# A change to a kernel

A Trainium2 kernel in raw Bass. Each change is traced through the code before it is run; then its result is given, and at the end why.

## The inputs

The reference program's inputs, by name, type and shape:

~~~text
x: float32 [2048, 128]
adj: int32 [2048, 2048]
L0_gnn_W: float32 [128, 128]
L0_gnn_b_W: float32 [128]
L0_gnn_a_vec: float32 [256]
L0_gnn_b_a: float32 [1]
L0_ffn_Wr: float32 [128, 64]
L0_ffn_br: float32 [64]
L0_ffn_W1: float32 [64, 128, 256]
L0_ffn_b1: float32 [64, 256]
L0_ffn_W2: float32 [64, 256, 128]
L0_ffn_b2: float32 [64, 128]
~~~

## The kernel

This version passes the check below. Parts that the changes do not touch are left out, as marked.

~~~python
from contextlib import ExitStack
import concourse.bass as bass
from concourse import mybir
def build(nc, x, adj, weights, biases, w1, b1, w2, b2, out):
    F32, BF16, I32, U32 = mybir.dt.float32, mybir.dt.bfloat16, mybir.dt.int32, mybir.dt.uint32
    ALU, ACT = mybir.AluOpType, mybir.ActivationFunctionType
    AX = mybir.AxisListType
    P = 128
    N, D = x.shape
    T = N // P
    E = b2.shape[0]
    HID = w2.shape[2] * P
    HB = HID // P
    TOPK = 2
    GRP = 4
    START = [0, 4, 8, 10, 12, 14, 15, T]
    NG = len(START) - 1
    SIZE = [START[q + 1] - START[q] for q in range(NG)]
    SLOT = [0, GRP, 0, 2, GRP, GRP + 2, GRP + 3]
    COUNTED = 2
    LAST = [START[q + 1] - 1 for q in range(NG)]
    PLACED = [(0, 0, 9), (0, 1, 10), (0, 2, 11), (0, 3, 11), (1, 4, 13), (1, 5, 13), (1, 6, 13), (1, 7, 15), (2, 8, 15), (2, 9, 15)]
    EARLY = 3
    NORMED = [(5 + 2 * i, 2 * i) for i in range(5)]
    LNS = [(t, t + 2) for t in range(0, T - 2, 2)] + [(T - 2, T - 1), (T - 1, T)]
    CB = 4
    ROW = D + 2
    ID_COL, GATE_COL = D, D + 1
    NB = TOPK * N // P + 1
    NG2 = (NB + 1) // 2
    STRIDE = N + 2
    DUMP = TOPK * N
    PAIRS = NB + E - 1
    UH, UY, UG = 4, 2, 8
    UW, RING, LATE = 4, 48, 4
    PACK = 4
    WORDS = -(-PAIRS // PACK)
    TAB = PACK * WORDS
    assert TOPK * E == P and TAB <= P and NB <= 64 and E <= 64
    EPS = 1e-5
    SLOPE = 0.2
    PENALTY = 2.0 ** 53
    HIGHEST = 3.0e38
    MAGIC = 1.5 * 2.0 ** 23
    ROUND = (P - 1) / (2.0 * P)
    AHEAD = 3
    ctx = ExitStack()
    with ctx:
        def sb(name, shape, dt=F32):
            return ctx.enter_context(nc.sbuf_tensor(name, shape, dt))
        def sem(name):
            return ctx.enter_context(nc.semaphore(name))
        table = nc.dram_tensor("table", (E * STRIDE + TOPK * P, ROW), I32, kind="Internal").ap()
        result = nc.dram_tensor("result", (DUMP + E + TOPK * P, D), F32, kind="Internal").ap()
        HEAD = 8
        arena = sb("arena", [P, HEAD * HID + 12 * N + 2 * T])
        def carver(at):
            def carve(width, *dims):
                view = arena[:, at[0]:at[0] + width]
                at[0] += width
                return view
            return carve
# ... lines 63 to 95 left out
        rows_in = sb("rows_in", [P, NG2, 2, ROW])
        rows_out = rows_in[:, 0:T, :, :]
        x2T = sb("x2T", [P, GRP * P])
        a2rep, bwrep, a2w = (x2T[:, k * P:(k + 1) * P] for k in range(3))
        ident = sb("ident", [P, P])
        before = sb("before", [P, P], BF16)
# ... lines 102 to 107 left out
        before_f, upto_f, upto_h = (sb(f"{k}_f", [E + 1, E]) for k in ("before", "upto", "upto_half"))
# ... lines 109 to 116 left out
        padrow = sb("padrow", [P, 1 + TOPK, ROW])
        first_row = sb("first_row", [E, 1])
        pad_at = sb("pad_at", [E, 1], I32)
        sidx = sb("sidx", [P, 1])
        halves = sb("halves", [E, 1])
        turn_e = sb("turn_e", [E, 1])
        edge = sb("edge", [E + 1, 1])
        mark = sb("mark", [E, 3])
        frac = sb("frac", [E, 1])
        num = sb("num", [E, 3])
        r_lo, r_hi, r_blk = (sb(f"r_{k}", [E + 1, TAB]) for k in ("lo", "hi", "blk"))
        r_slot, r_hot = (sb(f"r_{k}", [E, TAB]) for k in ("slot", "hot"))
        b1_s = sb("b1_s", [E, HID])
        pidx_i = sb("pidx_i", [P, 1], I32)
        pidx = sb("pidx", [P, 1])
        ids = sb("ids", [P, T, TOPK], I32)
        expo = sb("expo", [P, T])
        wts = sb("wts", [P, 2 * D + E + 4])
        w_s, wt_s, wr_s = wts[:, 0:D], wts[:, D:2 * D + 1], wts[:, 2 * D + 1:2 * D + 1 + E]
        a_s, bw_c = wts[:, 2 * D + 1 + E:2 * D + 3 + E], wts[:, 2 * D + 3 + E:2 * D + 4 + E]
        a_sum = sb("a_sum", [P, 1])
        bss = sb("bss", [P, D + 1 + E])
        hbias, br_s = bss[:, 0:D + 1], bss[:, D + 1:D + 1 + E]
        b2_s = sb("b2_s", [TOPK * E, D])
        st = sb("st", [P, T, 6])
        mv = sb("mv", [P, T, 2])
        ve = sb("ve", [P, T])
        rstd = sb("rstd", [P, T])
        ve2, rstd2 = ve, rstd
        total = sb("total", [P, T])
        spread = sb("spread", [P, T])
        off = sb("off", [P, D])
        tneg = sb("tneg", [P, T])
        r8 = sb("r8", [P, T])
        c_lo = sb("c_lo", [P, T])
        rinv = sb("rinv", [P, T])
        top8 = sb("top8", [P, GRP, 8])
        idx8 = sb("idx8", [P, GRP, 8], U32)
        idxf = sb("idxf", [P, T, TOPK])
        hot = sb("hot", [P, TOPK, 2 * GRP, E])
        both = sb("both", [P, 2 * GRP, E], BF16)
        cnt = sb("cnt", [P, COUNTED + 1, E], BF16)
        cnt_t = sb("cnt_t", [P, 2, E], BF16)
        rk = sb("rk", [P, TOPK, GRP, E])
        rank = sb("rank", [P, TOPK, GRP])
        pos = sb("pos", [P, T, TOPK], I32)
        gd = sb("gd", [P, T])
        ge = sb("ge", [P, T])
        gs = sb("gs", [P, T])
        gate = sb("gate", [P, TOPK, T])
        nm2 = sb("nm2", [P, T])
        bank = [ctx.enter_context(nc.psum_tensor(f"bank{i}", [P, 512], F32)) for i in range(8)]
        OB, M0, M1 = bank[4:6], bank[6], bank[7]
        LB, RB = [M0] * (NG - 2) + [bank[0], bank[1]], [M1] * (NG - 1) + [bank[2]]
        ends, coded, sides, b1_at = bank[0][0:E, 0:3], bank[4][0:1, 0:2 * WORDS], bank[5], bank[3][:, 0:HB * TAB]
        d_x = [sem(f"d_x{i}") for i in range(4)]
        d_wts = sem("d_wts")
        d_bss = sem("d_bss")
        d_bias = sem("d_bias")
        s_nm = sem("s_nm")
        s_xT3 = sem("s_xT3")
        d_w1 = sem("d_w1")
        d_w2 = sem("d_w2")
        d_late1 = [sem(f"d_late1_{i}") for i in range((E - RING) // LATE)]
        d_late2 = [sem(f"d_late2_{i}") for i in range((E - RING) // LATE)]
        d_adj = [sem(f"d_adj{i}") for i in range(4)]
        d_put = sem("d_put")
        d_tail = sem("d_tail")
        s_set = sem("s_set")
        s_rows = sem("s_rows")
        s_pad = sem("s_pad")
        s_half = sem("s_half")
        s_ids = sem("s_ids")
        s_const = sem("s_const")
        s_pool = sem("s_pool")
        s_prep = sem("s_prep")
        s_stat = sem("s_stat")
        s_rstd = sem("s_rstd")
        s_norm = sem("s_norm")
        s_norm3 = sem("s_norm3")
        s_lift = sem("s_lift")
        s_lifted = sem("s_lifted")
        s_xT = sem("s_xT")
        s_xTs = sem("s_xTs")
        s_wa = sem("s_wa")
        s_was = sem("s_was")
        s_tr = sem("s_tr")
        s_trs = sem("s_trs")
        s_h = sem("s_h")
        s_hs = sem("s_hs")
        s_pen = sem("s_pen")
        s_z = sem("s_z")
        s_s8 = sem("s_s8")
        s_rv = sem("s_rv")
        s_lo = sem("s_lo")
        s_low = sem("s_low")
        s_lk = sem("s_lk")
        s_pt = sem("s_pt")
        s_ea = sem("s_ea")
        s_o = sem("s_o")
        s_ri = sem("s_ri")
        s_x1 = sem("s_x1")
        s_spread = sem("s_spread")
        s_ve2 = sem("s_ve2")
        s_rstd2 = sem("s_rstd2")
        s_row = sem("s_row")
        s_x2t = sem("s_x2t")
        s_x2s = sem("s_x2s")
        s_lgp = sem("s_lgp")
        s_lg = sem("s_lg")
        s_dve = sem("s_dve")
        s_gd = sem("s_gd")
        s_ge = sem("s_ge")
        s_gate = sem("s_gate")
        s_both = sem("s_both")
        s_cnt = sem("s_cnt")
        s_rk = sem("s_rk")
        s_pos = sem("s_pos")
        s_comb = sem("s_comb")
        s_pl = sem("s_pl")
        s_ct = sem("s_ct")
        s_cts = sem("s_cts")
        s_b2 = sem("s_b2")
        s_base = sem("s_base")
        s_tp = sem("s_tp")
        s_tab = sem("s_tab")
        s_edge = sem("s_edge")
        s_num = sem("s_num")
        s_mark = sem("s_mark")
        s_frac = sem("s_frac")
        s_where = sem("s_where")
        s_step = sem("s_step")
        s_b1 = sem("s_b1")
        s_above = sem("s_above")
        s_gidx = sem("s_gidx")
        s_mask = sem("s_mask")
        s_zero = sem("s_zero")
        s_tri = sem("s_tri")
        e_g = [sem(f"e_g{i}") for i in range(UG)]
        e_w = sem("e_w")
        e_xt = sem("e_xt")
        e_xts = sem("e_xts")
        e_h = sem("e_h")
        e_ha = sem("e_ha")
        e_hb = sem("e_hb")
        e_y = sem("e_y")
        e_acc = sem("e_acc")
        e_gated = sem("e_gated")
        e_put = sem("e_put")
        e_last = sem("e_last")
        d_z = [sem(f"d_z{i}") for i in range(6)]
        s_f1 = sem("s_f1")
        s_f2 = sem("s_f2")
        d_out = sem("d_out")
        s_nm2 = sem("s_nm2")
        block = ctx.enter_context(nc.Block())
        def hp(p, b):
            return bank[2 * (p % 2) + b][:, 0:P]
        def yp(p):
            return bank[4 + p % UY][:, 0:D]
        def xp(b):
            return bank[6 + b % 2][:, 0:2 * P]
        def kept(q):
            return slice(SLOT[q], SLOT[q] + SIZE[q])
        def low(t):
            return low_r[:, t % 2, :]
        def load_words(engine, name, k, i0, i1):
            regs = [engine.alloc_register(f"{name}{i}") for i in range(i0, i1)]
            engine.load(regs, words[0:1, k, i0:i1])
            return [engine.snap(r, min_val=0, max_val=64 ** PACK - 1) for r in regs]
        def field(regs, p, most):
            return nc.s_assert_within(regs[p // PACK] // 64 ** (p % PACK) % 64, 0, most,
                                      skip_runtime_bounds_check_because="the table's numbers are in range by construction")
        def block_of(regs, p):
            return field(regs, p, NB - 1)
        def slot_of(regs, p):
            return field(regs, p, RING - 1)
        @block.sync
        def _(sp):
            xt = x.rearrange("(p t) d -> p t d", p=P)
            for c in range(4):
                sp.dma_start(xs[:, 4 * c:4 * c + 4, :], xt[:, 4 * c:4 * c + 4, :]).then_inc(d_x[c], 16)
            for k in range(TOPK):
                sp.dma_start(b2_s[k * E:(k + 1) * E, :], b2).then_inc(d_bias, 16)
            sp.dma_start(b1_s[:, :], b1).then_inc(d_bias, 16)
            for t in range(8, T):
                sp.wait_ge(s_lk, t - 3)
                e0, ne = (t - 8) * (RING // 8), RING // 8
                sp.dma_start(w2s[:, e0:e0 + ne, :, :], w2[:, e0:e0 + ne, :, :]).then_inc(d_w2, 16)
            for c in range(RING // HEAD):
                if c == 1:
                    sp.wait_ge(s_z, T)
                if c == RING // HEAD - 1:
                    sp.wait_ge(s_lk, T - 1)
                e0 = c * HEAD
                sp.dma_start(w1s[:, e0:e0 + HEAD, :], w1[:, e0:e0 + HEAD, :]).then_inc(d_w1, 16)
            for c in range((E - RING) // LATE):
                e0, u0 = RING + c * LATE, c * LATE
                done = NB + u0 + LATE - 1
                sp.wait_ge(e_w, done)
                sp.dma_start(w1s[:, u0:u0 + LATE, :], w1[:, e0:e0 + LATE, :]).then_inc(d_late1[c], 16)
                sp.wait_ge(e_y, done)
                sp.dma_start(w2s[:, u0:u0 + LATE, :, :], w2[:, e0:e0 + LATE, :, :]).then_inc(d_late2[c], 16)
            sp.wait_ge(e_put, 16 * NB)
            zt = result[0:DUMP, :].rearrange("(k p t) d -> p k t d", k=TOPK, p=P)
            for c in range(2):
                sp.dma_start(zl[:, 0, 8 * c:8 * c + 8, :], zt[:, 0, 8 * c:8 * c + 8, :]).then_inc(d_z[c], 16)
            for c in range(4):
                sp.dma_start(zl[:, 1, 4 * c:4 * c + 4, :], zt[:, 1, 4 * c:4 * c + 4, :]).then_inc(d_z[2 + c], 16)
            ot = out.rearrange("(p t) d -> p t d", p=P)
            for c in range(4):
                sp.wait_ge(s_f2, c + 1)
                sp.dma_start(ot[:, 4 * c:4 * c + 4, :], xs[:, 4 * c:4 * c + 4, :]).then_inc(d_out, 16)
            sp.wait_ge(d_out, 64)
        @block.gpsimd
        def _(pool):
            def link(ins, n=[0]):
                n[0] += 1
                ins.then_inc(s_pl, 1)
                pool.wait_ge(s_pl, n[0])
            def load(t):
                if t >= 4:
                    pool.wait_ge(s_pen, t - 3)
                pool.dma_start(adj_r[:, t % 4, :], adj[t * P:(t + 1) * P, :]).then_inc(d_adj[t % 4], 16)
            pool.memset(expo[:, :], -0.5)
            link(pool.memset(ident[:, :], 0.0))
            pool.affine_select(out=ident[:, :], in_=ident[:, :], compare_op=ALU.not_equal, fill=1.0,
                               base=0, pattern=[[-1, P]], channel_multiplier=1).then_inc(s_const, 1)
            pool.memset(h[:, :, D + 1:D + 2], 1.0).then_inc(s_pool, 1)
            link(pool.memset(ones[:, :], 1.0))
            pool.affine_select(out=before[:, :], in_=ones[:, :], compare_op=ALU.is_gt, fill=0.0,
                               base=0, pattern=[[1, P]], channel_multiplier=-1).then_inc(s_pool, 1)
            pool.affine_select(out=upto[:, :], in_=ones[:, :], compare_op=ALU.is_ge, fill=0.0,
                               base=0, pattern=[[1, P]], channel_multiplier=-1).then_inc(s_pool, 1)
            pool.iota(iota_i[:, :], pattern=[[1, P]], base=0, channel_multiplier=0)
            pool.iota(ids[:, :, :], pattern=[[1, T], [N, TOPK]], base=0, channel_multiplier=T)
            link(pool.iota(pidx_i[:, :], pattern=[[1, 1]], base=0, channel_multiplier=1))
            pool.tensor_copy(iota_p[:, :], iota_i[:, :])
            pool.tensor_copy(pidx[:, :], pidx_i[:, :])
            pool.tensor_copy(rows_out[:, :, :, ID_COL], ids[:, :, :])
            pool.memset(cnt[:, 0, :], 0.0).then_inc(s_pool, 1)
            load(0)
            for c in range(4):
                pool.wait_ge(s_stat, c + 1)
                ct = slice(4 * c, 4 * c + 4)
                pool.tensor_tensor(rstd[:, ct], ve[:, ct], expo[:, ct], ALU.pow).then_inc(s_rstd, 1)
                pool.wait_ge(s_rstd, c + 1)
                pool.tensor_tensor(nm2[:, ct], nm2[:, ct], rstd[:, ct], ALU.mult).then_inc(s_nm, 1)
                if c == 0:
                    load(1)
            load(2)
            load(3)
            def rstd_of(i):
                t0, t1 = LNS[i]
                pool.wait_ge(s_spread, t1)
                pool.tensor_scalar(nm2[:, t0:t1], total[:, t0:t1], -1.0 / D, None, ALU.mult)
                pool.tensor_scalar(ve2[:, t0:t1], spread[:, t0:t1], 1.0 / D ** 3, EPS, ALU.mult, ALU.add).then_inc(s_ve2, 1)
                pool.wait_ge(s_ve2, i + 1)
                pool.tensor_tensor(rstd2[:, t0:t1], ve2[:, t0:t1], expo[:, t0:t1], ALU.pow).then_inc(s_rstd2, 1)
                pool.wait_ge(s_rstd2, i + 1)
                pool.tensor_tensor(nm2[:, t0:t1], nm2[:, t0:t1], rstd2[:, t0:t1], ALU.mult).then_inc(s_nm2, 1)
            def counts(q):
                pool.wait_ge(s_both, q + 1)
                b = both[:, kept(q), :]
                acc = cnt[:, q, :]
                for g in range(SIZE[q] - 1):
                    link(pool.tensor_tensor(cnt_t[:, g % 2, :], acc, b[:, g, :], ALU.add))
                    acc = cnt_t[:, g % 2, :]
                pool.tensor_tensor(cnt[:, q + 1, :], acc, b[:, SIZE[q] - 1, :], ALU.add).then_inc(s_cnt, 1)
            def place(q, t):
                pool.wait_ge(s_pos, q + 1)
                for k in range(TOPK):
                    pool.indirect_dma_start(table[:, :], bass.IndirectOffsetOnAxis(pos[:, t, k:k + 1], 0),
                                            rows_out[:, t, k, :].bitcast(I32), None).then_inc(d_put, 16)
            load(4)
            pool.tensor_copy(before_f[0:E, :], before[0:E, 0:E])
            pool.tensor_copy(upto_f[0:E, :], upto[0:E, 0:E])
            pool.tensor_scalar(upto_h[0:E, :], upto[0:E, 0:E], 0.5, None, ALU.mult)
            pool.tensor_scalar(part[:, :], iota_p[0:E, :], -1.0 / P, ROUND, ALU.mult, ALU.add)
            pool.tensor_scalar(first_row[:, :], pidx[0:E, :], float(STRIDE), -0.5, ALU.mult, ALU.add)
            pool.memset(turn_e[:, :], -1.0)
            pool.iota(steps_i[:, 0:TAB], pattern=[[1, TAB]], base=int(MAGIC), channel_multiplier=-1)
            pool.iota(steps_i[:, TAB:TAB + NB], pattern=[[1, NB]], base=int(MAGIC), channel_multiplier=0)
            link(pool.iota(steps_i[:, TAB + NB:TAB + NB + NG2], pattern=[[P, NG2]], base=0, channel_multiplier=1))
            pool.affine_select(out=turn_e[:, :], in_=turn_e[:, :], compare_op=ALU.not_equal, fill=RING - 1.0,
                               base=1 - RING, pattern=[[1, 1]], channel_multiplier=1)
            pool.tensor_copy(steps[:, :], steps_i[:, :]).then_inc(s_tri, 1)
            pool.wait_ge(s_tri, 1)
            for s in range(T):
                for q, t, at in PLACED:
                    if s == at:
                        place(q, t)
                if s + 5 < T:
                    load(s + 5)
                if s >= 4 and s % 2 == 0:
                    rstd_of(s // 2 - 2)
                for q in range(COUNTED):
                    if s == LAST[q] + 5:
                        counts(q)
            rstd_of(6)
            rstd_of(7)
            for t in (10, 11):
                place(3, t)
            rstd_of(8)
            for q in range(4, NG):
                for t in range(START[q], START[q + 1]):
                    place(q, t)
            pool.wait_ge(s_rows, 1)
            pool.wait_ge(s_pad, 1)
            pool.indirect_dma_start(table[:, :], bass.IndirectOffsetOnAxis(pad_at[:, 0:1], 0),
                                    padrow[0:E, 0, :].bitcast(I32), None).then_inc(d_put, 16)
            pool.wait_ge(s_gidx, 1)
            pool.wait_ge(d_tail, 16)
            pool.wait_ge(d_put, 16 * (TOPK * T + 1))
            two_rows = table.rearrange("(r two) w -> r (two w)", two=2)
            for g in range(NG2):
                if g >= UG:
                    pool.wait_ge(e_g[g % UG], 16 * (g // UG))
                if g >= AHEAD:
                    pool.wait_ge(e_xt, g - AHEAD + 1)
                pool.indirect_dma_start(rows_in[:, g, :, :].rearrange("p j w -> p (j w)").bitcast(I32), None, two_rows,
                                        bass.IndirectOffsetOnAxis(gidx[:, g:g + 1], 0)).then_inc(e_g[g % UG], 16)
            pool.wait_ge(s_tab, 1)
            for b in range(NB):
                if b % (2 * UG) == 0 and b < 4 * UG:
                    pool.wait_ge(s_ids, b // (2 * UG) + 1)
                if b == NB - 1:
                    pool.wait_ge(e_last, 1)
                else:
                    pairs_through = pool.value_load(rtab[:, b:b + 1], min_val=1, max_val=PAIRS)
                    pool.wait_ge(e_acc, pairs_through)
                    pool.nop(nofuse=True)
                    pool.tensor_scalar(y_all[:, b, :], y_all[:, b, :], slot_gate[:, b:b + 1], None, ALU.mult).then_inc(e_gated, 1)
                    pool.wait_ge(e_gated, b + 1)
                pool.indirect_dma_start(result[:, :], bass.IndirectOffsetOnAxis(slot_id[:, b:b + 1], 0),
                                        y_all[:, b, :], None).then_inc(e_put, 16)
        @block.scalar
        def _(act):
            act.dma_start(wts[:, :], weights).then_inc(d_wts, 16)
            act.dma_start(bss[:, :], biases.to_broadcast([P, D + 1 + E])).then_inc(d_bss, 16)
            act.wait_ge(d_wts, 16)
            act.activation(a2rep[:, :], a_s[:, 1:2].to_broadcast([P, P]), ACT.Copy)
            act.activation(bwrep[:, :], bw_c[:, 0:1].to_broadcast([P, P]), ACT.Copy)
            act.activation(a_sum[:, :], a_s[:, 0:1], ACT.Identity, bias=a_s[:, 1:2]).then_inc(s_prep, 1)
            def scale(c):
                act.wait_ge(s_nm, c + 1)
                for t in range(4 * c, 4 * c + 4):
                    ins = act.activation(xh[:, t, :], xs[:, t, :], ACT.Identity, bias=nm2[:, t:t + 1], scale=rstd[:, t:t + 1])
                ins.then_inc(s_norm, 1)
            def trow_evac(b):
                act.wait_ge(s_tr, b + 1)
                act.activation(trow[:, 512 * b:512 * b + 512], bank[b][:, :], ACT.Copy, scale=-1.0).then_inc(s_trs, 1)
# ... lines 469 to 484 left out
            def h_evac(c):
                act.wait_ge(s_h, c + 1)
                act.activation(h[:, 2 * c:2 * c + 2, 0:D + 1],
                               bank[4 + c % 4][:, 0:2 * (D + 1)].rearrange("p (t d) -> p t d", t=2), ACT.Copy).then_inc(s_hs, 1)
            def slope(t0, t1):
                act.wait_ge(s_hs, t1 // 2)
                act.activation(s8[:, t0:t1], h[:, t0:t1, D], ACT.Identity, bias=lift[:, 0:1], scale=1.0 - SLOPE).then_inc(s_s8, 1)
# ... lines 492 to 510 left out
            def evac(t):
                for b in range(4):
                    for q in range(NG):
                        if b == 2 and q < EARLY and t == LAST[q] + 3:
                            route_a(q)
                    if t == T - 1 and b == 2:
                        deviation(T - 2)
                    act.wait_ge(s_pt, 4 * t + b + 1)
                    if t >= 2:
                        act.wait_ge(s_o, t - 1)
                    act.activation(pt_r[:, t % 2, CB * b:CB * b + CB, :].rearrange("p c i -> p (c i)"),
                                   bank[b][:, :], ACT.Exp, scale=-1.0).then_inc(s_ea, 1)
            def deviation(t):
                act.wait_ge(s_x1, t + 1)
                if t:
                    act.wait_ge(s_spread, t)
                act.activation(off[:, :], xs[:, t, :], ACT.Square, bias=total[:, t:t + 1], scale=-float(D),
                               accum_out=spread[:, t:t + 1]).then_inc(s_spread, 1)
            def norm(t):
                act.wait_ge(s_nm2, t // 2 + 1 if t < T - 1 else T // 2 + 1)
                act.activation(rows_out[:, t, :, 0:D],
                               xs[:, t, :].rearrange("p (k d) -> p k d", k=1).to_broadcast([P, TOPK, D]),
                               ACT.Identity, bias=nm2[:, t:t + 1], scale=rstd2[:, t:t + 1]).then_inc(s_row, 1)
            def route_a(q):
                act.wait_ge(s_x2t, q + 1)
                n = SIZE[q] * P
                act.activation(x2T[:, 0:n], LB[q][:, 0:n], ACT.Copy).then_inc(s_x2s, 1)
            def route_b(q):
                rows = slice(START[q], START[q + 1])
                act.wait_ge(s_gd, q + 1)
                act.activation(ge[:, rows], gd[:, rows], ACT.Exp).then_inc(s_ge, 1)
            for s in range(T):
                scores(s)
# ... lines 544 to 549 left out
                for at, t in NORMED:
                    if s == at:
                        norm(t)
                        norm(t + 1)
                for q in range(EARLY):
                    if s == LAST[q] + 5:
                        route_b(q)
                if s == T - 1:
# ... lines 558 to 582 left out
            def x_evac(g):
                act.wait_ge(e_xt, g + 1)
                act.activation(xT_all[:, 2 * P * g:2 * P * g + 2 * P].rearrange("p (h j i) -> p h j i", h=2, j=2),
                               xp(g).rearrange("p (j h i) -> p h j i", h=2, j=2), ACT.Copy).then_inc(e_xts, 1)
            def relu(p):
                act.wait_ge(e_h, p + 1)
                act.activation(hT[:, p % UH, 0, :], hp(p, 0), ACT.Relu, bias=b1p[:, 0, p:p + 1]).then_inc(e_ha, 1)
            def fetch(p):
                if RING <= p < E and (p - RING) % LATE == 0:
                    act.wait_ge(d_late1[(p - RING) // LATE], 16)
                if p >= UW:
                    act.wait_ge(e_h, p - UW + 1)
                u = slot_of(slots, p)
                act.activation(w1u[:, p % UW, :], w1s[:, bass.ds(u, 1), :].rearrange("p e h -> p (e h)"), ACT.Copy).then_inc(e_w, 1)
# ... lines 597 to 614 left out
        def _(dve):
            chain = [0]
            def link(ins):
                chain[0] += 1
                ins.then_inc(s_dve, 1)
                dve.wait_ge(s_dve, chain[0])
            def stats(c):
                dve.wait_ge(d_x[c], 16)
                for t in range(4 * c, 4 * c + 4):
                    ins = dve.bn_stats(st[:, t, :], xs[:, t, :])
                link(ins)
                for t in range(4 * c, 4 * c + 4):
                    ins = dve.bn_aggr(mv[:, t, :], st[:, t, :])
                link(ins)
                dve.tensor_scalar(nm2[:, 4 * c:4 * c + 4], mv[:, 4 * c:4 * c + 4, 0], -1.0, None, ALU.mult)
                dve.tensor_scalar(ve[:, 4 * c:4 * c + 4], mv[:, 4 * c:4 * c + 4, 1], EPS, None, ALU.add).then_inc(s_stat, 1)
            def xT_evac(b):
                dve.wait_ge(s_xT, b + 1)
                dve.tensor_copy(xhT[:, 512 * b:512 * b + 512], bank[b][:, :]).then_inc(s_xTs, 1)
# ... lines 634 to 647 left out
            dve.wait_ge(s_set, 1)
            dve.tensor_scalar(sidx[0:P // 2, :], pidx[0:P // 2, :], 2.0, None, ALU.mult)
            dve.tensor_scalar(sidx[P // 2:P, :], pidx[P // 2:P, :], 2.0, 1.0 - P, ALU.mult, ALU.add)
            for into in (r_lo, r_hi, r_blk):
                dve.tensor_copy(into[E:E + 1, :], iota_p[E:E + 1, 0:TAB])
            for k in range(1 + TOPK):
                ins = dve.tensor_scalar(padrow[:, k, ID_COL:ID_COL + 1], pidx[:, :], float(DUMP + (E + (k - 1) * P if k else 0)), None, ALU.add)
            ins.then_inc(s_rows, 1)
            for c in range(4):
                stats(c)
            def penalty(t):
                dve.wait_ge(d_adj[t % 4], 16 * (t // 4 + 1))
                if t >= 2:
                    dve.wait_ge(s_z, t - 1)
                dve.tensor_scalar(pen[:, t % 2, :], adj_r[:, t % 4, :], 0, PENALTY, ALU.is_le, ALU.mult).then_inc(s_pen, 1)
            def scores(t):
                if t == 0:
                    dve.wait_ge(s_trs, 4)
                if t >= 3:
                    dve.wait_ge(s_pt, 4 * (t - 2))
                dve.wait_ge(s_pen, t + 1)
                dve.tensor_tensor_reduce(out=z_r[:, t % 3, :], in0=pen[:, t % 2, :], in1=trow[:, :], scale=1.0,
                                         scalar=HIGHEST, op0=ALU.add, op1=ALU.min, accum_out=tneg[:, t:t + 1]).then_inc(s_z, 1)
            def leaky(t):
                dve.wait_ge(s_low, t + 1)
                z = z_r[:, t % 3, :]
                dve.scalar_tensor_tensor(z, z, tneg[:, t:t + 1], low(t), ALU.subtract, ALU.min).then_inc(s_lk, 1)
            def residual(t):
                dve.wait_ge(s_o, t + 1)
                dve.reciprocal(rinv[:, t:t + 1], OB[t % 2][:, D + 1:D + 2]).then_inc(s_ri, 1)
                dve.wait_ge(s_ri, t + 1)
                if t == 0:
                    dve.wait_ge(s_lifted, 1)
                dve.scalar_tensor_tensor(xs[:, t, :], OB[t % 2][:, 0:D], rinv[:, t:t + 1], xs[:, t, :],
                                         ALU.mult, ALU.add, accum_out=total[:, t:t + 1]).then_inc(s_x1, 1)
            def top2(q):
                n = SIZE[q]
                dve.wait_ge(s_lgp, q + 1)
                for g in range(n):
                    ins = dve.max(top8[:, g, :], LB[q][:, E * g:E * g + E])
                link(ins)
                rows = slice(START[q], START[q + 1])
                dve.tensor_tensor(gd[:, rows], top8[:, 0:n, 1], top8[:, 0:n, 0], ALU.subtract).then_inc(s_gd, 1)
                for g in range(n):
                    ins = dve.max_index(idx8[:, g, :], top8[:, g, :], LB[q][:, E * g:E * g + E])
                ins.then_inc(s_lg, 1)
                dve.wait_ge(s_lg, q + 1)
                link(dve.tensor_copy(idxf[:, rows, :], idx8[:, 0:n, 0:TOPK]))
                if q >= COUNTED:
                    dve.wait_ge(s_cnt, min(q // 2, COUNTED))
                link(dve.tensor_tensor(hot[:, :, kept(q), :],
                                       iota_e[:, :].rearrange("p (k g e) -> p k g e", k=1, g=1).to_broadcast([P, TOPK, n, E]),
                                       idxf[:, rows, :].rearrange("p g (k e) -> p k g e", e=1).to_broadcast([P, TOPK, n, E]), ALU.is_equal))
                dve.tensor_tensor(both[:, kept(q), :], hot[:, 0, kept(q), :], hot[:, 1, kept(q), :], ALU.add).then_inc(s_both, 1)
            def place(q):
                n = SIZE[q]
                rows = slice(START[q], START[q + 1])
                dve.wait_ge(s_ge, q + 1)
                link(dve.tensor_scalar(gs[:, rows], ge[:, rows], 1.0, None, ALU.add))
                link(dve.reciprocal(gate[:, 0, rows], gs[:, rows]))
                dve.tensor_tensor(gate[:, 1, rows], ge[:, rows], gate[:, 0, rows], ALU.mult).then_inc(s_gate, 1)
                dve.wait_ge(s_rk, q + 1)
                link(dve.tensor_tensor(rk[:, :, 0:n, :],
                                       RB[q][:, 0:n * E].rearrange("p (k g e) -> p k g e", k=1, g=n).to_broadcast([P, TOPK, n, E]),
                                       hot[:, :, kept(q), :], ALU.mult))
                link(dve.tensor_reduce(rank[:, :, 0:n], rk[:, :, 0:n, :], AX.X, ALU.add))
                dve.wait_ge(s_gate, q + 1)
                dve.tensor_copy(rows_out[:, rows, :, GATE_COL], gate[:, :, rows].rearrange("p k g -> p g k"))
                dve.scalar_tensor_tensor(pos[:, rows, :].rearrange("p g k -> p k g"), idxf[:, rows, :].rearrange("p g k -> p k g"), float(STRIDE),
                                         rank[:, :, 0:n], ALU.mult, ALU.add).then_inc(s_pos, 1)
            def base(q):
                dve.wait_ge(s_b2, q + 1)
                xq = xs[:, 4 * q:4 * q + 4, :].rearrange("p g d -> p (g d)")
                dve.tensor_tensor(xq, xq, bank[q][:, :], ALU.add).then_inc(s_base, 1)
            xT_evac(0)
            penalty(0)
            dve.wait_ge(s_nm, 4)
            for t in range(12, T):
                ins = dve.tensor_scalar(xh[:, t, :], xs[:, t, :], rstd[:, t:t + 1], nm2[:, t:t + 1], ALU.mult, ALU.add)
            ins.then_inc(s_norm3, 1)
            xT_evac(1)
            xT_evac(2)
            penalty(1)
            dve.wait_ge(s_norm, 3)
            dve.wait_ge(s_norm3, 1)
            for c in range(4):
                xc = xs[:, 4 * c:4 * c + 4, :]
                ins = dve.tensor_tensor(xc, xc, hbias[:, 0:D].rearrange("p (t d) -> p t d", t=1).to_broadcast([P, 4, D]), ALU.add)
            ins.then_inc(s_lifted, 1)
            scores(0)
            for s in range(1, T):
                scores(s)
                if s + 1 < T:
                    penalty(s + 1)
                if s >= 3:
                    residual(s - 3)
                for q in range(EARLY):
                    if s == LAST[q] + 5:
                        top2(q)
                leaky(s - 1)
                for q in range(EARLY):
                    if s == LAST[q] + 5:
                        place(q)
            leaky(T - 1)
            residual(T - 3)
            top2(3)
            residual(T - 2)
            place(3)
            top2(4)
            place(4)
            residual(T - 1)
            top2(5)
            place(5)
            top2(6)
            place(6)
            c_e, side_e, w_e = (num[:, k:k + 1] for k in range(3))
            first_e, last_e, last_g = (mark[:, k:k + 1] for k in range(3))
            dve.wait_ge(s_tri, 1)
            dve.wait_ge(s_rows, 1)
            dve.wait_ge(s_tp, 1)
            dve.tensor_scalar(halves[:, :], M0[0:E, 0:1], 0.5, MAGIC, ALU.mult, ALU.add).then_inc(s_half, 1)
            dve.tensor_scalar(pad_at[:, :], M0[0:E, 0:1], first_row[:, :], None, ALU.add).then_inc(s_pad, 1)
            dve.wait_ge(s_half, 1)
            dve.tensor_scalar(edge[0:E, :], halves[:, :], MAGIC, 2.0 / P, ALU.subtract, ALU.mult).then_inc(s_edge, 1)
            dve.tensor_scalar(c_e, halves[:, :], 2.0, -2.0 * MAGIC, ALU.mult, ALU.add)
            dve.tensor_scalar(side_e, halves[:, :], 2.0, P - 2.0 * MAGIC, ALU.mult, ALU.add)
            dve.tensor_scalar(w_e, halves[:, :], -1.0, MAGIC + STRIDE // 2, ALU.mult, ALU.add).then_inc(s_num, 1)
            dve.wait_ge(s_tp, 2)
            dve.tensor_scalar(mark[:, :], ends, MAGIC, None, ALU.add).then_inc(s_mark, 1)
            dve.wait_ge(s_mark, 1)
            dve.wait_ge(s_num, 1)
            dve.scalar_tensor_tensor(frac[:, :], last_g, MAGIC, ends[:, 2:3], ALU.subtract, ALU.subtract).then_inc(s_frac, 1)
            dve.tensor_scalar(w_later, block_at[:, 0:NG2], last_g, w_e, ALU.is_gt, ALU.mult)
            dve.tensor_scalar(w_here, block_at[:, 0:NG2], last_g, w_e, ALU.is_equal, ALU.mult)
            dve.tensor_scalar(w_done, block_at, last_e, None, ALU.is_ge)
            dve.wait_ge(s_frac, 1)
            dve.tensor_scalar(in_block, part[:, :], frac[:, :], None, ALU.is_le).then_inc(s_where, 1)
            dve.tensor_scalar(r_blk[0:E, :], pair_of, last_e, None, ALU.is_gt)
            dve.tensor_scalar(r_slot[:, :], pair_of, last_e, turn_e[:, :], ALU.is_gt, ALU.mult).then_inc(s_step, 1)
            dve.wait_ge(s_step, 1)
            dve.tensor_scalar(r_lo[0:E, :], pair_of, last_e, side_e, ALU.is_gt, ALU.mult)
            dve.tensor_scalar(r_hi[0:E, :], pair_of, first_e, c_e, ALU.is_ge, ALU.mult)
            dve.scalar_tensor_tensor(r_hot[:, :], pair_of, first_e, r_blk[0:E, :], ALU.is_ge, ALU.subtract).then_inc(s_step, 1)
            dve.wait_ge(s_tp, 3)
            dve.tensor_tensor(gidx, M1[:, 0:NG2], slot_at, ALU.add).then_inc(s_gidx, 1)
            dve.scalar_tensor_tensor(rtab, iota_b[0:1, :], 1.0, M1[0:1, P:P + NB], ALU.add, ALU.add)
            dve.wait_ge(s_tp, 4)
            dve.tensor_copy(words, coded.rearrange("p (k i) -> p k i", k=2)).then_inc(s_tab, 1)
            dve.wait_ge(s_tp, 5)
            lo, hi = (sides[:, k * P:k * P + TAB] for k in range(2))
            dve.tensor_scalar(above, lo, sidx[:, :], None, ALU.is_le).then_inc(s_above, 1)
            dve.wait_ge(s_above, 1)
            dve.scalar_tensor_tensor(mask, hi, sidx[:, :], above, ALU.is_gt, ALU.mult).then_inc(s_mask, 1)
            dve.wait_ge(s_mask, 1)
            def relu(p):
                dve.wait_ge(e_h, p + 1)
                dve.tensor_scalar(hT[:, p % UH, 1, :], hp(p, 1), b1p[:, 1, p:p + 1], 0.0, ALU.add, ALU.max).then_inc(e_hb, 1)
            def gather(p, b):
                dve.wait_ge(e_y, p + 1)
                if p:
                    dve.wait_ge(e_acc, p)
                y = y_all[:, bass.ds(b, 1), :].rearrange("p b d -> p (b d)")
                dve.scalar_tensor_tensor(y, yp(p), mask[:, p:p + 1], y, ALU.mult, ALU.add).then_inc(e_acc, 1)
            dve.wait_ge(s_zero, 2)
            dve.wait_ge(s_tab, 1)
            blocks = load_words(dve, "dve_b", 0, 0, WORDS)
            dve.wait_ge(s_b1, 1)
            relu(0)
            relu(1)
            for p in range(PAIRS):
                if p + 2 < PAIRS:
                    relu(p + 2)
                gather(p, block_of(blocks, p))
                if p < TOPK * T:
                    t, k = p // TOPK, p % TOPK
                    ins = dve.tensor_scalar(comb[:, t, k, :], iota_e, idxf[:, t, k:k + 1], gate[:, k, t:t + 1], ALU.is_equal, ALU.mult)
                    if p == TOPK * T - 1:
                        ins.then_inc(s_comb, 1)
                for n, (p0, g0, g1) in enumerate(((2 * UG, 0, UG), (NB, UG, NG2))):
                    if p == p0:
                        dve.wait_ge(e_xt, g1)
                    if p0 <= p < p0 + 4:
                        u, j = (p - p0) // 2, (p - p0) % 2
                        at, to = slice(u * P // 2, (u + 1) * P // 2), slice(j * P // 2, (j + 1) * P // 2)
                        dve.tensor_copy(slot_id[to, 2 * g0 + u:2 * g1:2], rows_in[at, g0:g1, j, ID_COL])
                        ins = dve.tensor_copy(slot_gate[to, 2 * g0 + u:2 * g1:2], rows_in[at, g0:g1, j, GATE_COL])
                        if p == p0 + 3:
                            ins.then_inc(s_ids, 1)
            dve.wait_ge(s_ids, 2)
            dve.wait_ge(e_acc, PAIRS)
            dve.tensor_scalar(y_all[:, NB - 1, :], y_all[:, NB - 1, :], slot_gate[:, NB - 1:NB], None, ALU.mult).then_inc(e_last, 1)
            for q in range(4):
                base(q)
            dve.wait_ge(s_base, 4)
            for c in range(2):
                dve.wait_ge(d_z[c], 16)
                ct = slice(8 * c, 8 * c + 8)
                dve.tensor_tensor(xs[:, ct, :], zl[:, 0, ct, :], xs[:, ct, :], ALU.add).then_inc(s_f1, 1)
            for c in range(4):
                dve.wait_ge(d_z[2 + c], 16)
                dve.wait_ge(s_f1, c // 2 + 1)
                ct = slice(4 * c, 4 * c + 4)
                dve.tensor_tensor(xs[:, ct, :], zl[:, 1, ct, :], xs[:, ct, :], ALU.add).then_inc(s_f2, 1)
        @block.tensor
        def _(pe):
            pe.wait_ge(s_prep, 1)
            pe.matmul(bank[4][:, 0:P], w_s[:, :], a2rep[:, :], start=True, stop=True)
            pe.matmul(bank[5][:, 0:1], w_s[:, :], a_s[:, 0:1], start=True, stop=True)
            pe.matmul(bank[6][:, 0:1], bwrep[:, :], a_sum[:, :], start=True, stop=True).then_inc(s_wa, 1)
            pe.wait_ge(s_const, 1)
            def turn_x(b):
                if b < 3:
                    pe.wait_ge(s_norm, b + 1)
                else:
                    pe.wait_ge(s_norm3, 1)
                for c in range(CB):
                    ins = pe.transpose(bank[b][:, P * c:P * c + P], xh[:, CB * b + c, :], ident[:, :])
                ins.then_inc(s_xT, 1)
            def xT_ready(b):
                if b < 3:
                    pe.wait_ge(s_xTs, b + 1)
                else:
                    pe.wait_ge(s_xT3, 1)
            def scores_row(b):
                xT_ready(b)
                pe.matmul(bank[b][:, :], a2w[:, :], xhT[:, 512 * b:512 * b + 512], start=True, stop=True).then_inc(s_tr, 1)
            def project(b):
                xT_ready(b)
                for c in (2 * b, 2 * b + 1):
                    if c >= 4:
                        pe.wait_ge(s_hs, c - 3)
                    for j in range(2):
                        t = 2 * c + j
                        ins = pe.matmul(bank[4 + c % 4][:, j * (D + 1):(j + 1) * (D + 1)], xhT[:, P * t:P * t + P],
                                        wt_s[:, :], start=True, stop=True)
                    ins.then_inc(s_h, 1)
# ... lines 884 to 894 left out
            def turn(t):
                pe.wait_ge(s_lk, t + 1)
                for b in range(4):
                    if t == 0:
                        pe.wait_ge(s_trs, b + 1)
                    else:
                        pe.wait_ge(s_ea, 4 * (t - 1) + b + 1)
                    for c in range(CB):
                        j = CB * b + c
                        ins = pe.transpose(bank[b][:, P * c:P * c + P], z_r[:, t % 3, P * j:P * j + P], ident[:, :])
                    ins.then_inc(s_pt, 1)
            def attend(t):
                if t >= 2:
                    pe.wait_ge(s_x1, t - 1)
                for q in range(EARLY):
                    if t == LAST[q] + 3:
                        route_a(q)
                if t == T - 2:
# ... lines 913 to 915 left out
                for j in range(T):
                    b = j // CB
                    for q in range(EARLY):
                        if j == T // 4 and t == LAST[q] + 3:
                            route_b(q)
                    if t == T - 1 and j == 8:
# ... lines 922 to 928 left out
            def route_a(q):
                pe.wait_ge(s_row, START[q + 1])
                if q >= NG - 2:
                    pe.wait_ge(s_ea, 4 * T)
                elif q >= 1:
                    pe.wait_ge(s_lg, q)
                for g in range(SIZE[q]):
                    ins = pe.transpose(LB[q][:, P * g:P * g + P], rows_out[:, START[q] + g, 0, 0:D], ident[:, :])
                ins.then_inc(s_x2t, 1)
            def route_b(q):
                pe.wait_ge(s_x2s, q + 1)
                n = SIZE[q]
                pe.matmul(LB[q][:, 0:n * E].rearrange("p (g e) -> p g e", g=n), ones_f[0:1, :],
                          br_s[0:1, :].rearrange("p (g e) -> p g e", g=1).to_broadcast([1, n, E]), start=True, stop=False)
                for g in range(n):
                    ins = pe.matmul(LB[q][:, E * g:E * g + E], x2T[:, P * g:P * g + P], wr_s[:, :], start=False, stop=g == n - 1)
                ins.then_inc(s_lgp, 1)
            def earlier(q):
                c = min(q, COUNTED)
                return [cnt[:, c, :]] + [both[:, SLOT[p] + j, :] for p in range(c, q) for j in range(SIZE[p])]
            def route_c(q):
# ... lines 950 to 954 left out
                for g in range(SIZE[q]):
                    rows = [(before, both[:, SLOT[q] + g, :])]
                    rows += [(ones, c) for c in earlier(q)]
                    rows += [(ones, both[:, SLOT[q] + j, :]) for j in range(g)]
                    for n, (lt, r) in enumerate(rows):
                        ins = pe.matmul(RB[q][:, E * g:E * g + E], lt[:, :], r, start=(n == 0), stop=(n == len(rows) - 1))
                ins.then_inc(s_rk, 1)
            for s in range(T):
                for q in range(EARLY):
                    if s == LAST[q] + 4:
                        route_c(q)
                turn(s)
# ... lines 967 to 1006 left out
            def take(g):
                pe.wait_ge(e_g[g % UG], 16 * (g // UG + 1))
                if g >= 2:
                    pe.wait_ge(e_xts, g - 1)
                for j in range(2):
                    ins = pe.transpose(xp(g)[:, j * P:(j + 1) * P], rows_in[:, g, j, 0:D], ident[:, :])
                ins.then_inc(e_xt, 1)
            def up(p):
                pe.wait_ge(e_w, p + 1)
                pe.wait_ge(e_xts, min(p, NB - 1) // 2 + 1)
                if p >= 2:
                    pe.wait_ge(e_ha, p - 1)
                    pe.wait_ge(e_hb, p - 1)
                column = block_of(blocks, p) * P
                for b in range(HB):
                    ins = pe.matmul(hp(p, b), w1u[:, p % UW, P * b:P * b + P], xT_all[:, bass.ds(column, P)], start=True, stop=True)
                ins.then_inc(e_h, 1)
            def down(p):
                if RING <= p < E and (p - RING) % LATE == 0:
                    pe.wait_ge(d_late2[(p - RING) // LATE], 16)
                u = slot_of(slots, p)
                pe.wait_ge(e_ha, p + 1)
                pe.wait_ge(e_hb, p + 1)
                if p >= UY:
                    pe.wait_ge(e_acc, p - UY + 1)
                for b in range(HB):
                    ins = pe.matmul(yp(p), hT[:, p % UH, b, :], w2s[:, bass.ds(u, 1), b, :].rearrange("p e d -> p (e d)"),
                                    start=(b == 0), stop=(b == HB - 1))
                ins.then_inc(e_y, 1)
# ... lines 1036 to 1063 left out
def kernel(**inputs):
# ... lines 1065 to 1072 left out
    arrays = {
        "x": a["x"],
        "adj": tiled,
        "weights": np.concatenate([w, w.T, np.zeros((d, 1), w.dtype), a["L0_ffn_Wr"], av.T, a["L0_gnn_b_W"][:, None]], axis=1),
        "biases": np.concatenate([a["L0_gnn_b_W"], a["L0_gnn_b_a"], a["L0_ffn_br"]])[None, :],
        "w1": a["L0_ffn_W1"].transpose(1, 0, 2),
        "b1": a["L0_ffn_b1"],
# ... lines 1080 to 1084 left out
    aps = [nc.dram_tensor(f"in_{k}", v.shape, mybir.dt.from_np(v.dtype), kind="ExternalInput").ap() for k, v in arrays.items()]
    out = nc.dram_tensor("out", a["x"].shape, mybir.dt.float32, kind="ExternalOutput").ap()
# ... lines 1087 to 1090 left out
~~~

## The check

Each version is built for the chip and then run in the instruction-level simulator with its race detector on. The run must end, and the outputs must be finite and agree with the reference within bounds. A version can fail by a data race, a semaphore race, a deadlock, NaN or inf, wrong values, a read of memory that it has not written, or a refusal by the build. The simulator fills memory that was never written with NaN and refuses most reads of bytes that still belong to an earlier tile. The race detector takes semaphore waits and drains, with what follows from them, as order. Queue order serves between TensorE's matmuls and transposes, except in the row-tile case below; on another engine it does not order a compute instruction's write after an earlier compute instruction's read, whatever the distance. It also counts as data races, when nothing orders them, two engines on one PSUM bank and 32-partition quadrant, reads included; two matmuls from different row tiles of one tiling mode into one bank and quadrant; and two Pool instructions in which different Q7 cores both read or both write the same 16 partitions, the cores being counted from each operand's start partition. A wait on an engine's compute instruction covers its earlier compute instructions. Most reads of SBUF or PSUM bytes last written under another tensor's name are refused, padding included.

## Change 1, to the kernel above

~~~diff
--- before.py
+++ after.py
@@ -163,6 +163,7 @@
         gd = sb("gd", [P, T])
         ge = sb("ge", [P, T])
         gs = sb("gs", [P, T])
+        minus = sb("minus", [P, T])
         gate = sb("gate", [P, TOPK, T])
         nm2 = sb("nm2", [P, T])
         bank = [ctx.enter_context(nc.psum_tensor(f"bank{i}", [P, 512], F32)) for i in range(8)]
@@ -228,6 +229,8 @@
         s_gd = sem("s_gd")
         s_ge = sem("s_ge")
         s_gate = sem("s_gate")
+        s_inv = sem("s_inv")
+        s_weights = sem("s_weights")
         s_both = sem("s_both")
         s_cnt = sem("s_cnt")
         s_rk = sem("s_rk")
@@ -339,6 +342,7 @@
                     pool.wait_ge(s_pen, t - 3)
                 pool.dma_start(adj_r[:, t % 4, :], adj[t * P:(t + 1) * P, :]).then_inc(d_adj[t % 4], 16)
             pool.memset(expo[:, :], -0.5)
+            pool.memset(minus[:, :], -1.0)
             link(pool.memset(ident[:, :], 0.0))
             pool.affine_select(out=ident[:, :], in_=ident[:, :], compare_op=ALU.not_equal, fill=1.0,
                                base=0, pattern=[[-1, P]], channel_multiplier=1).then_inc(s_const, 1)
@@ -383,6 +387,15 @@
                     link(pool.tensor_tensor(cnt_t[:, g % 2, :], acc, b[:, g, :], ALU.add))
                     acc = cnt_t[:, g % 2, :]
                 pool.tensor_tensor(cnt[:, q + 1, :], acc, b[:, SIZE[q] - 1, :], ALU.add).then_inc(s_cnt, 1)
+            def gates(q):
+                rows = slice(START[q], START[q + 1])
+                pool.wait_ge(s_ge, q + 1)
+                link(pool.tensor_scalar(gs[:, rows], ge[:, rows], 1.0, None, ALU.add))
+                pool.tensor_tensor(gate[:, 0, rows], gs[:, rows], minus[:, rows], ALU.pow).then_inc(s_inv, 1)
+                pool.wait_ge(s_inv, q + 1)
+                pool.tensor_tensor(gate[:, 1, rows], ge[:, rows], gate[:, 0, rows], ALU.mult).then_inc(s_weights, 1)
+                pool.wait_ge(s_weights, q + 1)
+                link(pool.tensor_copy(rows_out[:, rows, :, GATE_COL], gate[:, :, rows].rearrange("p k g -> p g k")))
             def place(q, t):
                 pool.wait_ge(s_pos, q + 1)
                 for k in range(TOPK):
@@ -413,6 +426,9 @@
                 for q in range(COUNTED):
                     if s == LAST[q] + 5:
                         counts(q)
+                for q in range(EARLY):
+                    if s == LAST[q] + 5:
+                        gates(q)
             rstd_of(6)
             rstd_of(7)
             for t in (10, 11):
@@ -702,17 +718,19 @@
             def place(q):
                 n = SIZE[q]
                 rows = slice(START[q], START[q + 1])
-                dve.wait_ge(s_ge, q + 1)
-                link(dve.tensor_scalar(gs[:, rows], ge[:, rows], 1.0, None, ALU.add))
-                link(dve.reciprocal(gate[:, 0, rows], gs[:, rows]))
-                dve.tensor_tensor(gate[:, 1, rows], ge[:, rows], gate[:, 0, rows], ALU.mult).then_inc(s_gate, 1)
+                if q >= EARLY:
+                    dve.wait_ge(s_ge, q + 1)
+                    link(dve.tensor_scalar(gs[:, rows], ge[:, rows], 1.0, None, ALU.add))
+                    link(dve.reciprocal(gate[:, 0, rows], gs[:, rows]))
+                    dve.tensor_tensor(gate[:, 1, rows], ge[:, rows], gate[:, 0, rows], ALU.mult).then_inc(s_gate, 1)
                 dve.wait_ge(s_rk, q + 1)
                 link(dve.tensor_tensor(rk[:, :, 0:n, :],
                                        RB[q][:, 0:n * E].rearrange("p (k g e) -> p k g e", k=1, g=n).to_broadcast([P, TOPK, n, E]),
                                        hot[:, :, kept(q), :], ALU.mult))
                 link(dve.tensor_reduce(rank[:, :, 0:n], rk[:, :, 0:n, :], AX.X, ALU.add))
-                dve.wait_ge(s_gate, q + 1)
-                dve.tensor_copy(rows_out[:, rows, :, GATE_COL], gate[:, :, rows].rearrange("p k g -> p g k"))
+                if q >= EARLY:
+                    dve.wait_ge(s_gate, q - EARLY + 1)
+                    dve.tensor_copy(rows_out[:, rows, :, GATE_COL], gate[:, :, rows].rearrange("p k g -> p g k"))
                 dve.scalar_tensor_tensor(pos[:, rows, :].rearrange("p g k -> p k g"), idxf[:, rows, :].rearrange("p g k -> p k g"), float(STRIDE),
                                          rank[:, :, 0:n], ALU.mult, ALU.add).then_inc(s_pos, 1)
             def base(q):
@@ -808,6 +826,7 @@
                     dve.wait_ge(e_acc, p)
                 y = y_all[:, bass.ds(b, 1), :].rearrange("p b d -> p (b d)")
                 dve.scalar_tensor_tensor(y, yp(p), mask[:, p:p + 1], y, ALU.mult, ALU.add).then_inc(e_acc, 1)
+            dve.wait_ge(s_weights, EARLY)
             dve.wait_ge(s_zero, 2)
             dve.wait_ge(s_tab, 1)
             blocks = load_words(dve, "dve_b", 0, 0, WORDS)
~~~

### Trace

1. The diff, hunk by hunk.
- Buffer `minus` [P, T] F32, 64 bytes per partition; semaphores `s_inv` and `s_weights`.
- Pool: `pool.memset(minus[:, :], -1.0)` after the `expo` memset.
- Pool: new `gates(q)` touching `gs`, `gate`, `ge`, `minus`, and `rows_out[..., GATE_COL]`.
- Pool loop: `gates(q)` at s = LAST[q] + 5 for q < EARLY = 3, after `counts`.
- DVE `place(q)`: gate arithmetic and the GATE_COL copy only for q >= 3; the `s_gate` wait becomes `q - EARLY + 1`.
- DVE: `dve.wait_ge(s_weights, EARLY)` before the expert loop.

2. Resources. The printed semaphore lists add up to about 124, with E = 64 giving four in each late list; two more make about 126, under the 256 that the Trainium skill's overview gives. Growth in SBUF is 64 bytes, and its total cannot be formed because arena siblings are left out.

3. Is `minus` written and visible before the first pow? The memset precedes `link(pool.memset(ident[:, :], 0.0))`. That link waits for its own increment of `s_pl`, and a wait on a compute instruction covers the engine's earlier compute ones. The first read is in `gates(0)`, much later on Pool. Every column 0..15 is written; columns 0..9 are used.

4. Legality. `gates` uses tensor_scalar add, tensor_tensor pow, tensor_tensor mult and tensor_copy, all on F32 SBUF operands, none in PSUM. The pow has the same form as `rstd`, with a tensor exponent. Base `gs` = 1 + exp(gd), with gd = second minus top <= 0, lies in (1, 2], so the power -1 gives the reciprocal, finite. For q=0, `rows` is 0:4: `gate[:, :, 0:4]` rearranged to "p g k" is [P,4,2], and `rows_out[:, 0:4, :, GATE_COL]` is [P,4,2]. For q=2, `rows` is 8:10, and both are [P,2,2].

5. Do Pool's own steps race? The GPSIMD page warns that consecutive Pool instructions are no barrier between cores. All operands here start at partition 0, so each core handles the same partitions throughout. Read after write also has waits: `gs` is linked; the pow increments `s_inv`, awaited at q+1; the mult increments `s_weights`, awaited at q+1; the copy is linked. At q=0,1,2 the values are 1,2,3 for each semaphore, with Pool the only incrementer. `link` keeps its counter in `n=[0]`, and extra calls, also among those in `counts`, keep value and wait in step.

6. Does Pool read `ge` correctly? `pool.wait_ge(s_ge, q + 1)` meets ACT's `act.activation(ge[:, rows], gd[:, rows], ACT.Exp).then_inc(s_ge, 1)`. ACT calls route_b in rising q, so value q+1 means group q is done. DVE's later waits at 4..7 remain matched to the same stream.

7. Does a table DMA leave before its gate column is filled? PLACED puts group 0 at s=9,10,11,11, group 1 at 13,13,13,15, group 2 at 15,15. `gates(0)` runs at s=3+5=8, `gates(1)` at 7+5=12, `gates(2)` at 9+5=14. In each case Pool has passed the link on the GATE_COL copy before it issues the first DMA of that group. This matters because `s_pos` no longer vouches for GATE_COL in early groups. `pos` is still covered by `pool.wait_ge(s_pos, q + 1)`. Columns 0:D come through `s_row`, PE route_a, `s_lgp`, DVE top2 and `s_pos`, a chain that the removed lines are not part of. ID_COL was written by Pool long before and is covered by intervening Pool waits.

8. Could Pool waiting on `s_ge` close a cycle? At s=8 Pool has issued load(13), done rstd_of(2) and counts(0). It needs ACT route_b(0) at ACT s=8, which needs `s_gd` 1 from DVE top2(0) at s=8. DVE there needs penalty(9) with load(9), issued at Pool s=4. ACT's norms up to s=7 need `s_nm2` 2, from Pool s=6. At s=12 ACT's earlier norms (s=11, tiles 6 and 7) need `s_nm2` 4, from Pool s=10. At s=14 ACT's norm(8), norm(9) at s=13 need 5, given by rstd_of(4) at Pool s=12, before gates(1). rstd_of(5) at s=14 comes ahead of gates(2). DVE at s=14 needs load(15), issued at Pool s=10, and `s_cnt` 1 from counts(0). None of these producers stands behind the gates call in Pool order. DVE `place(q)` for early groups no longer waits directly for ACT or Pool gates. The left-out parts of the ACT and PE loops are not changed; no printed need points backward.

9. Did the removed DVE waits order anything else? The first is `s_ge` q+1, covering ACT up to route_b(q). DVE work that follows includes scores(9) into `z_r[:, 0]`: its old PE readers are covered by `s_pt` 28, and the ACT reader of z by `s_low`, awaited in leaky(6). Residuals write `xs[:, t]`; the ACT scaling reads were closed by `s_norm` 3. top2(q+1) writes `gd` in other columns. `top8` is read only on DVE, with the semaphore `s_lg` and links. `hot` slots 0,1 are reused by q=2: place(0)'s reader of `hot` is linked. `both` slots 0,1 are guarded against PE by `s_rk` in place(0), and against Pool by `s_cnt` 1. The second removed wait, `s_gate`, concerned only DVE's own gate writes.

10. Is the renumbered `s_gate` exact? First increment comes at q=3, with wait 3-3+1 = 1; q=4 waits 2; q=6 waits 4, with four increments in all. A leftover q+1 would have hung, but it was changed. Route_c's left-out lines cannot be read here; nothing printed outside place waits on `s_gate`.

11. Readers of `gate` by another engine now: DVE `comb` reads `gate[:, k, t:t + 1]` for t = 0..15 in the expert loop. t < 10 was written by Pool. `dve.wait_ge(s_weights, EARLY)` waits for 3, the last mult, which covers all three pow results too. Pool reaches it at s=14, before the gathers, so no cycle. t >= 10 was written by DVE and awaited via `s_gate`.

12. Do DVE and Pool overlap in `gs`, `gate` or GATE_COL? Pool writes columns or rows 0..9, DVE 10..15. The interleaved strided writes to `rows_out` touch distinct bytes for distinct t. Later gathers overwrite `rows_in` only after `d_put` reaches 16*33, and every early source DMA follows the linked copy. Its DVE readers wait `e_xt`, which follows the gathers.

13. Weighing: no fault was found. The riskiest new access is the table DMA reading a GATE_COL that Pool now writes, closed by the link on Pool's `tensor_copy` in `gates`; next is DVE's `comb` read, closed by `dve.wait_ge(s_weights, EARLY)`. What remains is the unseen route_c and scores lines. The forecast is that the version passes.

Verdict before the run: it passes the check (chance of passing: 91 in 100).

### Result

The version passed the check. It also gave the right result on a Trainium2 chip.

## Why change 1 passed

A near version failed with a semaphore race:

~~~text
SemaphoreRace: DVE (I-3182) increments semaphore 170:s_gate from 3 to 4 and is not ordered after Pool (I-328)'s wait for it >= 3, which can be met by Pool (I-326) (incremented it to 3) and also by this update: on hardware the wait may pass after either.
~~~

From that version to this one:

~~~diff
--- before.py
+++ after.py
@@ -231,4 +231,5 @@
         s_gate = sem("s_gate")
         s_inv = sem("s_inv")
+        s_weights = sem("s_weights")
         s_both = sem("s_both")
         s_cnt = sem("s_cnt")
@@ -393,6 +394,6 @@
                 pool.tensor_tensor(gate[:, 0, rows], gs[:, rows], minus[:, rows], ALU.pow).then_inc(s_inv, 1)
                 pool.wait_ge(s_inv, q + 1)
-                pool.tensor_tensor(gate[:, 1, rows], ge[:, rows], gate[:, 0, rows], ALU.mult).then_inc(s_gate, 1)
-                pool.wait_ge(s_gate, q + 1)
+                pool.tensor_tensor(gate[:, 1, rows], ge[:, rows], gate[:, 0, rows], ALU.mult).then_inc(s_weights, 1)
+                pool.wait_ge(s_weights, q + 1)
                 link(pool.tensor_copy(rows_out[:, rows, :, GATE_COL], gate[:, :, rows].rearrange("p k g -> p g k")))
             def place(q, t):
@@ -729,5 +730,5 @@
                 link(dve.tensor_reduce(rank[:, :, 0:n], rk[:, :, 0:n, :], AX.X, ALU.add))
                 if q >= EARLY:
-                    dve.wait_ge(s_gate, q + 1)
+                    dve.wait_ge(s_gate, q - EARLY + 1)
                     dve.tensor_copy(rows_out[:, rows, :, GATE_COL], gate[:, :, rows].rearrange("p k g -> p g k"))
                 dve.scalar_tensor_tensor(pos[:, rows, :].rearrange("p g k -> p k g"), idxf[:, rows, :].rearrange("p g k -> p k g"), float(STRIDE),
@@ -826,4 +827,5 @@
                 y = y_all[:, bass.ds(b, 1), :].rearrange("p b d -> p (b d)")
                 dve.scalar_tensor_tensor(y, yp(p), mask[:, p:p + 1], y, ALU.mult, ALU.add).then_inc(e_acc, 1)
+            dve.wait_ge(s_weights, EARLY)
             dve.wait_ge(s_zero, 2)
             dve.wait_ge(s_tab, 1)
~~~

In the changed code Pool computes gates for groups 0 to 2 and DVE for groups 3 to 6. The easiest place to break is completion counting across these two engines.

`pool.wait_ge(s_weights, q + 1)` must mean that Pool's own `gate[:, 1, rows]` product has finished before `rows_out` is copied. Pool alone increments `s_weights`, so the values 1, 2, 3 are unambiguous. DVE alone increments `s_gate`, and `dve.wait_ge(s_gate, q - EARLY + 1)` waits for 1 to 4. `dve.wait_ge(s_weights, EARLY)` then orders Pool's columns 0 to 9 before DVE's `comb` reads.

The near version put both producers on `s_gate`. Its message names DVE's increment from 3 to 4, the first that DVE makes, in `place(3)`, as unordered after Pool's wait for 3, which is `pool.wait_ge(s_gate, q + 1)` in `gates(2)`. In `place(3)` DVE waits on `s_ge` before that increment and on `s_rk` only after it; by the message, nothing that DVE has waited for by then follows Pool's wait. Pool could therefore be released by DVE's increment instead of its own product. The message supplies the rule: a wait must not be one that a different increment, ordered neither after the wait nor after the increments that the wait counted, can also meet.

There the shared total of 7 also covered Pool's gates for DVE. After the split, `dve.wait_ge(s_weights, EARLY)` states that order directly. It also follows from the printed chain `e_g`, `e_xt`, `e_xts`, `e_h` that `relu(0)` waits for, since Pool issues the gathers after `gates`; dropping the explicit wait was not run.

The trace in hindsight. The forecast was right. Steps 5 and 10 decided it: Pool is the only incrementer of `s_inv` and `s_weights`, and DVE supplies all four `s_gate` increments. Step 11 closes the new DVE read of Pool's gates.

The recount gives 124 semaphores before the change and 126 after, and 33 puts before the gathers, as stated.

Step 10 noted that a leftover `q + 1` would hang, but never asked what a counter shared by Pool and DVE would do; the near version shows that as a semaphore race. Step 6's rising order of `route_b` is printed only for groups 0 to 2, and later calls are left out. The pass settles that doubt and those on `route_c` and `scores` for the check.

To carry over. When part of a loop's work moves to another engine, check that a semaphore is not left with two producers where an increment of one is ordered neither after a wait nor after the increments that the wait counted; after splitting it, recount every wait and find the wait that still covers the moved writes for later readers.
